# A change to a kernel

A Trainium2 kernel in raw Bass. Each change is traced through the code before it is run; then its result is given, and at the end why.

## The inputs

From the reference program:

~~~python
kernel_name = 'mk_xattn_ffn_d1_seqx_r4_7d3f17'
~~~

The reference program's inputs, by name, type and shape:

~~~text
x: float32 [2, 512, 1024]
ctx_4096: float32 [2, 1024, 1024]
L0_xattn_Wq: float32 [1024, 4096]
L0_xattn_Wk: float32 [1024, 1024]
L0_xattn_Wv: float32 [1024, 1024]
L0_xattn_Wo: float32 [4096, 1024]
L0_xattn_q_norm_w: float32 [128]
L0_xattn_k_norm_w: float32 [128]
L0_ffn_A: float32 [64, 16, 1024]
L0_ffn_B: float32 [64, 1024, 16]
L0_ffn_Wr: float32 [64, 1024]
~~~

## The kernel

This version passes the check below. Parts that the changes do not touch are left out, as marked.

~~~python
import concourse.bass as bass
from concourse import mybir
from contextlib import ExitStack
F32 = mybir.dt.float32
F32R = mybir.dt.float32r
F16 = mybir.dt.float16
ACT = mybir.ActivationFunctionType
ALU = mybir.AluOpType
AX = mybir.AxisListType
P = 128
NB = 2
SQ = 512
SC = 1024
SK = SC + SQ
D = 1024
DC = D // P
HEADS = 32
KVH = 8
DH = 128
GRP = HEADS // KVH
QT = SQ // P
KT = SK // P
CW = 512
HPC = CW // DH
# ... lines 25 to 29 left out
GATE_SCALE = 32.0 / RANK
def split_matmul(nc, out, w_hi, w_lo, x_hi, x_lo, start, stop):
    nc.tensor.matmul(out, w_hi, x_hi, start=start, stop=False)
# ... lines 33 to 39 stand in the diff
    PIECE = DC * CTX_PIECE
    WROWS = PIECE // CW
    WP = DC // WROWS
    CP = SC // CTX_PIECE
    CT = SC // P
    RU = 6
    LAG_E = 3
    LO_PARTS = 2
    SPECIAL = 3
    SCALE = 2.0 ** 12
    TINY = 1e-30
    with ExitStack() as ctx:
        def sb(name, shape, dt=F32):
            return ctx.enter_context(nc.sbuf_tensor(name, shape, dt))
        def sem(name):
            return sems.enter_context(nc.semaphore(name))
# ... lines 56 to 59 left out
        kvx_hi = sb("kvx_hi", [P, DC, SQ], F32R)
        kvx_lo = sb("kvx_lo", [P, DC, SQ], F32R)
        w_hi = sb("w_hi", [P, 2, DC, CW], F32R)
        w_lo = sb("w_lo", [P, 2, DC, CW], F32R)
# ... lines 64 to 71 stand in the diff
        ss = sb("ss", [P, 2, 3, HPC])
        wn = sb("wn", [P, DH])
        wst = sb("wst", [P, 3])
        eps = sb("eps_a", [P, 2])
        ps_u = ctx.enter_context(nc.psum_tensor("ps_u", [P, RU, CW], F32))
# ... lines 77 to 86 left out
        s_unit = sem("a_unit")
        s_sq = sem("a_sq")
        s_ssum = sem("a_ssum")
        s_sqrt = sem("a_sqrt")
        s_rs = sem("a_rs")
        s_kn = sem("a_kn")
# ... lines 93 to 99 stand in the diff
        s_lnv = sem("a_lnv")
        s_lnq = sem("a_lnq")
        s_lnr = sem("a_lnr")
# ... lines 103 to 107 left out
        UNITS = []
# ... lines 109 to 118 left out
        NU = len(UNITS)
# ... lines 120 to 122 left out
        COLUMN = [0] * NCHUNK
        for b, kind, c, t, ch in UNITS:
            COLUMN[ch] = {"k": c, "v": NKV + c, "q": 2 * NKV + c}[kind]
        NORMED = [u for u in range(NU) if UNITS[u][1] != "v"]
# ... lines 127 to 132 stand in the diff
        SPREAD_AT = {2: 0, 4: 1, 7: 2, 9: 3, B1 - 2: 4, B1: 5, B1 + 3: 6, B1 + 5: 7}
        ITEMS = [("w", 0, 0, -1), ("c", 0, 0, -1), ("w", 0, 1, -1), ("c", 0, 1, 0), ("c", 0, 2, 1), ("c", 0, 3, 3),
                 ("w", 1, 0, 5), ("w", 1, 1, 6)]
        CTX_WITH = [2 * NKV + 1 + 2 * p for p in range(CP)]
# ... lines 137 to 141 left out
        SPLIT_AT = {}
# ... lines 143 to 151 left out
        def split_target(i):
            kind, n, p, _ = ITEMS[i]
# ... lines 154 to 163 left out
        def wait_split(eng, i):
            if i < SPECIAL:
                eng.wait_ge(s_flo, 2 * (i + 1))
            else:
                eng.wait_ge(s_lo, LO_PARTS * (i + 1 - SPECIAL))
# ... lines 169 to 177 stand in the diff
                if kind == "w":
                    src = w_view[:, p * WROWS:(p + 1) * WROWS, COLUMN[n] * CW:(COLUMN[n] + 1) * CW]
                else:
                    src = ctx_t[n].rearrange("(j p) t -> p j t", p=P)[:, :, p * CTX_PIECE:(p + 1) * CTX_PIECE]
                if i >= 2:
                    wait_split(sp, i - 2)
                sp.dma_start(stage[:, i % 2, :].rearrange("p (j n) -> p j n", j=src.shape[1]),
                             src).then_inc(s_stage[i % 2], 16)
# ... lines 186 to 196 left out
            for s in range(1, NU + 1):
# ... lines 198 to 201 left out
                if s - 1 in NTH:
                    n = NTH[s - 1]
                    sp.wait_ge(s_l16, n + 1)
                    if n >= 3:
# ... lines 206 to 211 stand in the diff
                        sp.wait_ge(sem, count)
                    for sem, count in stored([u for u in OUT if u < B1]):
                        sp.wait_ge(sem, count)
                    loads.first(sp)
        def gpsimd(pool):
            nc.gpsimd.memset(eps[:, 0:1], RMS_EPS / (SCALE * SCALE)).then_inc(s_eps, 1)
            nc.gpsimd.memset(eps[:, 1:2], LN_EPS).then_inc(s_eps, 1)
            nc.gpsimd.memset(ident[:, :], 0.0).then_inc(s_id, 1)
# ... lines 220 to 228 left out
        def tensor(pe):
            pe.wait_ge(s_id, 2)
            def product(u):
                b, kind, c, t, ch = UNITS[u]
                hi, lo, cols = tokens(t)
# ... lines 234 to 240 left out
                last.then_inc(s_unit, 1)
            for u in range(NU):
                b, kind, c, t, ch = UNITS[u]
# ... lines 244 to 246 left out
                    if t >= CT:
                        pe.wait_ge(s_xlo, 2 * (QT * b + t - CT + 1))
                if u >= RU:
# ... lines 250 to 255 stand in the diff
                    tt = SPREAD_AT[u]
                    pe.wait_ge(s_xn, tt + 1)
                    for e in range(2):
# ... lines 259 to 265 left out
        def scalar(act):
            for i, w in enumerate((q_norm, k_norm)):
                act.dma_start(kn[:, 0, i * DH:(i + 1) * DH], w.partition_broadcast(P)).then_inc(s_w, 16)
            def split_hi(i):
                kind, n, p, _ = ITEMS[i]
                hi, lo = split_target(i)
                act.wait_ge(s_stage[i % 2], 16 * (i // 2 + 1))
                if kind == "w" and n >= 2:
                    act.wait_ge(s_unit, FINAL[n - 2] + 1)
                if kind == "c" and n:
                    act.wait_ge(s_unit, CTX_LEFT + 1)
                for rws in cut(hi, 2):
                    nc.scalar.activation(hi[:, rws, :], raw_of(i, hi)[:, rws, :], ACT.Copy).then_inc(s_hi, 1)
            for i in range(SPECIAL):
# ... lines 280 to 291 stand in the diff
                heads = slice(c * HPC, (c + 1) * HPC)
                act.wait_ge(s_turn[n % 3], turned(n))
                for h in range(2):
                    place = k_s[heads, b, h, :, t * P:(t + 1) * P] if kind == "k" else \
# ... lines 296 to 313 stand in the diff
                early = [i for i in SPLIT_AT.get(s, []) if i < 2 * SPECIAL]
                for i in early:
                    split_hi(i)
                if s in NTH:
                    n = NTH[s]
                    act.wait_ge(s_unit, s + 1)
                    if n >= 2:
                        act.wait_ge(s_l16, n - 1)
                    nc.scalar.activation(kn[:, n % 2, :], ps_u[:, s % RU, :], ACT.Square).then_inc(s_sq, 1)
                if s - 1 in NTH:
                    n = NTH[s - 1]
                    act.wait_ge(s_kn, n + 1)
# ... lines 326 to 333 stand in the diff
                    n = NTH[s]
                    act.wait_ge(s_ssum, n + 1)
                    nc.scalar.activation(ss[:, n % 2, 1, :], ss[:, n % 2, 0, :], ACT.Sqrt, bias=eps[:, 0:1],
                                         scale=1.0 / (DH * SCALE * SCALE)).then_inc(s_sqrt, 1)
# ... lines 338 to 346 stand in the diff
                        act.wait_ge(s_unit, B1 - 2 * QT + tt + 1)
                    for e in range(2):
                        act.wait_ge(s_xtr, 2 * tt + e + 1)
                        nc.scalar.activation(
                            kvx_hi[:, e * HPC:(e + 1) * HPC, tt % QT * P:(tt % QT + 1) * P],
                            ps_x[:, e, :].rearrange("p (j t) -> p j t", j=HPC), ACT.Copy).then_inc(s_xhi, 1)
# ... lines 353 to 357 left out
        def vector(dve):
            for i in range(SPECIAL):
                hi, lo = split_target(i)
# ... lines 361 to 383 left out
            def normed(u):
# ... lines 385 to 388 left out
                if UNITS[u][1] == "q":
                    for h in range(HPC):
                        cols = slice(h * DH, (h + 1) * DH)
                        last = nc.vector.scalar_tensor_tensor(kn[:, n % 2, cols], ps_u[:, u % RU, cols],
                                                              ss[:, n % 2, 2, h:h + 1], wn[:, :], ALU.mult, ALU.mult)
                    last.then_inc(s_kn, 1)
                    return
                nc.vector.tensor_tensor(kn[:, n % 2, :].rearrange("p (h d) -> p h d", h=HPC),
# ... lines 397 to 407 stand in the diff
                    dve.wait_ge(s_hi, 2 * i + h + 1)
                    nc.vector.tensor_tensor(lo[:, rws, :], raw_of(i, hi)[:, rws, :], hi[:, rws, :].bitcast(F32),
                                            ALU.subtract).then_inc(s_lo, 1)
            LINKS = 2
            for s in range(NU + LAG_E):
                if s - 1 in NORM_AT:
                    tt = NORM_AT[s - 1]
                    dve.wait_ge(s_lnq, tt + 1)
                    nc.vector.reciprocal(ln_r[:, tt % 2, 1:2], ln_r[:, tt % 2, 0:1]).then_inc(s_lnr, 1)
                    dve.wait_ge(s_lnr, tt + 1)
                    nc.vector.tensor_scalar(xt[:, tt % 2, :], xt[:, tt % 2, :], ln_mv[:, tt % 2, 0:1],
                                            ln_r[:, tt % 2, 1:2], ALU.subtract, ALU.mult).then_inc(s_xn, 1)
                early = [i for i in SPLIT_AT.get(s, []) if i < 2 * SPECIAL]
                for i in early:
                    split_lo(i)
                if s in NTH:
                    variance(s)
# ... lines 425 to 431 stand in the diff
                if s in SPREAD_AT:
                    tt = SPREAD_AT[s]
                    for e in range(2):
                        dve.wait_ge(s_xhi, 2 * tt + e + 1)
                        dst = slice(tt % QT * P, (tt % QT + 1) * P)
                        nc.vector.tensor_tensor(
                            kvx_lo[:, e * HPC:(e + 1) * HPC, dst],
                            ps_x[:, e, :].rearrange("p (j t) -> p j t", j=HPC),
                            kvx_hi[:, e * HPC:(e + 1) * HPC, dst].bitcast(F32), ALU.subtract).then_inc(s_xlo, 1)
# ... lines 441 to 448 left out
    banks = {u % RU: OUT[u] + 1 for u in range(NU - RU, NU)}
    return stored(range(NU)), banks, (sync, gpsimd, tensor, scalar, vector)
class TokenNorm:
    NE = D // CW
    def __init__(self, nc, ctx, acc, y, ident):
        def sem(name):
            return ctx.enter_context(nc.semaphore(name))
        self.nc, self.acc, self.ident = nc, acc, ident
        self.y_hi = y[:, 0:DC * SQ].rearrange("p (j t) -> p j t", j=DC)
        self.y_lo = y[:, DC * SQ:2 * DC * SQ].rearrange("p (j t) -> p j t", j=DC)
        self.st = ctx.enter_context(nc.sbuf_tensor("n_st", [P, self.NE, 6], F32))
        self.mv = ctx.enter_context(nc.sbuf_tensor("n_mv", [P, 2], F32))
        self.r = ctx.enter_context(nc.sbuf_tensor("n_r", [P, 2], F32))
        self.s_link = sem("n_link")
        self.s_var = sem("n_var")
        self.s_root = sem("n_root")
        self.s_yn = sem("n_yn")
        self.s_xtr = sem("n_xtr")
        self.s_xhi = sem("n_xhi")
        self.s_xlo = sem("n_xlo")
    def norm_vector(self, dve, t, yn):
        nc, st, mv, r = self.nc, self.st, self.mv, self.r
# ... lines 471 to 505 left out
    def spread_vector(self, dve, t, banks):
        n = t % QT
        for e in range(self.NE):
            dve.wait_ge(self.s_xhi, self.NE * t + e + 1)
            rows, cols = slice(e * HPC, (e + 1) * HPC), slice(n * P, (n + 1) * P)
# ... lines 511 to 521 stand in the diff
        def take(arena, n):
            cuts[0] += n
            return arena[:, cuts[0] - n:cuts[0]]
# ... lines 525 to 534 stand in the diff
        self.k_s, self.v_s, self.q_s = k_s, v_s, q_s
# ... lines 536 to 541 stand in the diff
    def key(self, eng, g, b, c):
        eng.dma_start(self.k16[:, :, self.key_place(b, c), :],
                      self.k_s[bass.ds(g, 1), b, :, :, c * CW:(c + 1) * CW].rearrange("o l d t -> d (o l) t"))\
# ... lines 545 to 553 stand in the diff
            .then_inc(self.s_q[n % 2], 16)
    def first(self, eng):
        for c in range(self.NC):
            self.key(eng, 0, 0, c)
        for n in range(2):
# ... lines 559 to 565 stand in the diff
    TOPS = BODY // NCH
    HALF = BODY // NB
    LAG_S = 12
    LAG_MAX = LAG_S + 1
    LAG_EXP = LAG_S + 3
    LAG_HI = LAG_S + 4
# ... lines 572 to 579 stand in the diff
    UNIT = HALF // N_WO
    PARTS = (3, 3, 2, 2, 2)
    PACKED = 5
    WHALF = D // 2
    WO_FROM = (GRP - 1) * KT + LAG_OLO + 2
    W_LEAD = 3
    SCALE = 2.0 ** 15
    V_CHUNK = loads.VT
    with ExitStack() as ctx:
        def sb(name, shape, dt=F32):
# ... lines 590 to 597 stand in the diff
        w_raw = sb("w_raw", [P, CW])[:, :]
        oraw = sb("oraw", [P, SQ])[:, :]
        pt16 = sb("pt16", [P, 2, 2 * KT, SQ], F16)
        mx = small[:, 0:2 * NCH].rearrange("p (r c) -> p r c", r=2)
# ... lines 602 to 608 left out
        ps_o = ctx.enter_context(nc.psum_tensor("ps_o", [P, SQ], F32))
        ps_m = ctx.enter_context(nc.psum_tensor("ps_m", [P, CW], F32))
        s_acc = sem("b_acc")
        s_carry = sem("b_carry")
# ... lines 613 to 620 left out
        s_rs = sem("b_rs")
        s_ri = sem("b_ri")
        s_hi = sem("b_hi")
# ... lines 624 to 631 stand in the diff
        s_olo = sem("b_olo")
        s_wo = sem("b_wo")
        s_add = sem("b_add")
# ... lines 635 to 637 left out
        def exists(k, y):
            return not (isinstance(k, int) and (k == 0 and y < 0 or k == KVH and y >= 0))
        def tiles(k, y):
            return k * BODY + (BODY + y + 1)
        def tops(k, t, each=1):
            return k * (each * TOPS) + each * (TOPS + t + 1)
        def turned(k, t):
            return k * (8 * TOPS) + (8 * TOPS + 16 * (t // 2 + 1))
        def heads(k, n):
            return k * HB + (HB + n + 1)
        def units(k, v):
# ... lines 649 to 658 left out
        for b in range(NB):
            for u in range(N_WO):
                for c in range(len(PARTS)):
                    raw = WO_FROM + b * HALF + u * UNIT + c
# ... lines 663 to 683 left out
        yn = pt16[:, 0, 0:8, :].rearrange("p t q -> p (t q)").bitcast(F32).rearrange("p (r d) -> p r d", r=2)
        def last_units(k):
            return isinstance(k, int) and k == KVH
        def alternate(k, b):
# ... lines 688 to 695 stand in the diff
        def w_piece(k, s, ahead=0):
            for raw, i in W_AT.items():
                if (raw - ahead) % BODY == s:
                    back = (raw - ahead) // BODY
# ... lines 700 to 702 left out
        def stores_done(eng):
            for sem, count in stores:
                eng.wait_ge(sem, count)
        def sync(sp):
            sp.sem_inc(s_wst, 32 * GRP)
            for r in range(2):
                sp.sem_inc(s_thi[r], 8 * TOPS)
# ... lines 710 to 716 stand in the diff
                sp.dma_start(pt16[:, n % 2, half * KT:(half + 1) * KT, i * P:(i + 1) * P],
                             p16[:, t % 2, half, :], transpose=True).then_inc(done[t % 2], 16)
            def fetch(k, s):
                first = isinstance(k, int) and k == 0
                n = s // KT
                if exists(k, s) and s % KT == 5 and not (first and n < 2):
                    sp.wait_ge(s_score, tiles(k, (n - 1) * KT - 1))
                    loads.query(sp, k, n)
                for b in range(NB):
# ... lines 726 to 728 left out
                    if s == start + 2:
                        sp.wait_ge(s_score, tiles(k, start - HALF - 1))
                        loads.key(sp, k, b, 0)
                    if s == start + LAG_S - 1:
                        for c in range(1, NCH):
# ... lines 734 to 742 stand in the diff
                    sp.wait_ge(s_wlo, splits(k, i - 1 - back * 2 * GRP))
                    sp.dma_start(w_raw, wo[bass.ds(k * (GRP * DH) + (h * DH - back * GRP * DH), DH),
                                            half * WHALF:(half + 1) * WHALF]).then_inc(s_wst, 16)
            def run(k):
                for s in slots(k):
# ... lines 748 to 752 left out
                    if t is not None:
                        turn(k, t, 1, s_lo, s_tlo)
            stores_done(sp)
            sp.dma_start(acc[:, :, :], x.rearrange("(t p) d -> p t d", p=P)).then_inc(s_acc, 16)
# ... lines 757 to 788 stand in the diff
                        pool.wait_ge(s_ohi, heads(k, n))
                        nc.gpsimd.tensor_tensor(o_lo[:, b, h, :], oraw, o_hi(b, h).bitcast(F32),
                                                ALU.subtract).then_inc(s_olo, 1)
                    if w_piece(k, s):
                        back, i = w_piece(k, s)
                        half, h = divmod(i, GRP)
                        cols = slice(half * WHALF, (half + 1) * WHALF)
                        pool.wait_ge(s_wst, k * (32 * GRP) + 32 * GRP * (1 - back) + 16 * (i + 1))
                        pool.wait_ge(s_wo, units(k, (N_WO + GRP - 1 if half == 0 else NB * N_WO - 1)
# ... lines 798 to 807 left out
        def tensor(pe):
# ... lines 809 to 811 left out
            def run(k):
                for s in slots(k):
                    y = s - LAG_S
                    if exists(k, y):
# ... lines 816 to 818 left out
                        b, r = n % HB // GRP, n % 2
                        if e == 0:
                            pe.wait_ge(loads.s_q[r], k * (8 * HB) + 16 * (n // 2 + 1))
                        if i == 0 and n % GRP == 0:
# ... lines 823 to 828 stand in the diff
                                     k16[:, 0, kc, :], k16[:, 1, kc, :], True, True).then_inc(s_score, 1)
                    if wo_part(k, s):
                        v, b, u, z0, z1 = wo_part(k, s)
                        if z0 == 0:
                            if u == 0:
                                pe.wait_ge(s_olo, heads(k, v // N_WO * GRP + GRP - 1))
                            if b == 0 and u % GRP == 0:
                                back = 0 if v >= 0 else 1
                                pe.wait_ge(s_wlo, splits(k, u + GRP - 1 - back * 2 * GRP))
# ... lines 838 to 849 left out
                    y = s - LAG_V
                    if exists(k, y):
# ... lines 852 to 865 stand in the diff
            for k in range(1, KVH + 1):
                run(k)
        def scalar(act):
            act.sem_inc(s_exp, TOPS)
            act.sem_inc(s_rs, TOPS)
            act.sem_inc(s_hi, 2 * TOPS)
            act.sem_inc(s_oraw, HB)
            act.sem_inc(s_ohi, HB)
            nc.scalar.activation(first_exp, ident[:, 0:1], ACT.Exp)
            nc.scalar.activation(exp_scale, score_scale, ACT.Copy, scale=-1.0).then_inc(s_esc, 1)
            act.wait_ge(s_esc, 1)
            def run(k):
                for s in slots(k):
                    n = at(k, s, LAG_O)
                    if n is not None:
# ... lines 881 to 887 stand in the diff
                        whole = ps_s[:, t % 2, :, :].rearrange("p c q -> p (c q)")
                        nc.scalar.activation(whole, whole, ACT.Exp, bias=nm[:, t % 2:t % 2 + 1],
                                             scale=exp_scale, accum_out=rs[:, t % 2, 0:1]).then_inc(s_exp, 1)
# ... lines 891 to 894 left out
                    if t is not None:
                        act.wait_ge(s_ri, tops(k, t))
                        act.wait_ge(s_thi[t % 2], turned(k, t - 2))
                        for part in (slice(0, 1), slice(1, NCH)):
                            nc.scalar.activation(p16[:, t % 2, 0, part.start * CW:part.stop * CW],
                                                 ps_s[:, t % 2, part, :].rearrange("p c q -> p (c q)"), ACT.Copy,
                                                 scale=ri[:, t % 2:t % 2 + 1]).then_inc(s_hi, 1)
                    n = at(k, s, LAG_O)
                    if n is not None:
                        b, h = n % HB // GRP, n % GRP
                        if h == 0:
# ... lines 906 to 919 stand in the diff
                        norm.spread_scalar(act, SPREAD_AT[s], ps_s[:, 0, 0:2, :])
            run(0)
            for k in range(1, KVH + 1):
                run(k)
        def vector(dve):
            dve.sem_inc(s_max, NCH * TOPS)
            dve.sem_inc(s_nm, TOPS)
            dve.sem_inc(s_ri, TOPS)
            dve.sem_inc(s_lo, 2 * TOPS)
            dve.sem_inc(s_add, NB * N_WO)
            def low(k, t, part):
                nc.vector.scalar_tensor_tensor(
                    p16[:, t % 2, 1, part.start * CW:part.stop * CW],
                    ps_s[:, t % 2, part, :].rearrange("p c q -> p (c q)"), ri[:, t % 2:t % 2 + 1],
                    p16[:, t % 2, 0, part.start * CW:part.stop * CW], ALU.mult, ALU.subtract).then_inc(s_lo, 1)
            def largest(k, t, i):
                dve.wait_ge(s_score, tiles(k, t * NCH + i))
                nc.vector.reduce_max(mx[:, t % 2, i:i + 1], ps_s[:, t % 2, chunks(t // QT, t % QT)[i], :], AX.X)\
# ... lines 938 to 943 stand in the diff
                    if t is not None:
                        dve.wait_ge(s_rs, tops(k, t))
                        nc.vector.reciprocal(ri[:, t % 2:t % 2 + 1], rs[:, t % 2, 1:2]).then_inc(s_ri, 1)
                    if ahead is not None:
                        largest(k, ahead, 1)
                    if t is not None:
                        dve.wait_ge(s_hi, tops(k, t, 2) - 1)
                        dve.wait_ge(s_tlo[t % 2], turned(k, t - 2))
# ... lines 952 to 960 left out
                    if ahead is not None:
                        largest(k, ahead, 2)
                        dve.wait_ge(s_max, tops(k, ahead, NCH))
                        dve.wait_ge(s_exp, tops(k, ahead - 2))
                        nc.vector.tensor_scalar(nmx[:, ahead % 2, :], mx[:, ahead % 2, :], score_scale, None, ALU.mult,
                                                ALU.min, accum_out=nm[:, ahead % 2:ahead % 2 + 1]).then_inc(s_nm, 1)
                    if t is not None:
                        dve.wait_ge(s_hi, tops(k, t, 2))
# ... lines 969 to 975 stand in the diff
                        norm.spread_vector(dve, SPREAD_AT[s], ps_s[:, 0, 0:2, :])
            run(0)
            for k in range(1, KVH + 1):
                run(k)
    return sync, gpsimd, tensor, scalar, vector
def experts(nc, a_t, b_r, acc, ident, stage, hgw, arena_b, norm, s_wr, out):
    TOP = 8
# ... lines 983 to 985 left out
    NE = D // CW
    NV = QT * NE
    with ExitStack() as ctx:
        def sb(name, shape, dt=F32):
            return ctx.enter_context(nc.sbuf_tensor(name, shape, dt))
        def sem(name):
            return ctx.enter_context(nc.semaphore(name))
# ... lines 993 to 1039 left out
        ITEMS = [(b, m) for b in range(NB) for m in range(MC)]
        STEPS = [("r", 0, 0), ("s", 0, 0)]
# ... lines 1042 to 1060 left out
        def _(pool):
            for i, (b, m) in enumerate(ITEMS):
                pool.wait_ge(s_stage[i % 2], 16 * (i // 2 + 1))
                raw = stage[:, i % 2, :]
                hi, lo = (half[:, m % 2, :, :].rearrange("p j n -> p (j n)") for half in (a_hi, a_lo))
# ... lines 1066 to 1170 left out
        def _(dve):
# ... lines 1172 to 1179 left out
            for kind, b, n in STEPS:
# ... lines 1181 to 1216 left out
                elif kind == "h":
                    if n > 0:
# ... lines 1219 to 1229 left out
                        if b == 0:
                            dve.wait_ge(s_bhi, m + 1)
                            nc.vector.tensor_tensor(b_lo[:, m, :], yn[:, m % 2, :],
                                                    b_hi[:, m, :].bitcast(F32), ALU.subtract).then_inc(s_blo, 1)
                elif kind == "y":
                    q = b * NV + n
                    dve.wait_ge(s_y, q + 1)
                    part = acc[:, b * QT + n // NE, n % NE * CW:(n % NE + 1) * CW]
                    nc.vector.tensor_tensor(part, part, ps_y[:, n % 2, :], ALU.add).then_inc(s_ot, 1)
def cross_attention_and_experts(nc, x, ctx_t, w_kvq, q_norm, k_norm, wo, a_t, b_r, wr_t, out):
# ... lines 1240 to 1252 stand in the diff
        stage = rows[:, 0:2 * D].rearrange("p (r d) -> p r d", r=2)
        p16 = rows[:, :].bitcast(F16).rearrange("p (r h t) -> p r h t", r=2, h=2)
# ... lines 1255 to 1269 stand in the diff
                def _(sp):
                    first[0](sp)
                    second[0](sp)
# ... lines 1273 to 1311 left out
~~~

## The check

Each version is built for the chip and then run in the instruction-level simulator with its race detector on. The run must end, and the outputs must be finite and agree with the reference within bounds. A version can fail by a data race, a semaphore race, a deadlock, NaN or inf, wrong values, a read of memory that it has not written, or a refusal by the build. The simulator fills memory that was never written with NaN and refuses most reads of bytes that still belong to an earlier tile.

## Change 1, to the kernel above

~~~diff
--- before.py
+++ after.py
@@ -33,7 +33,7 @@
     nc.tensor.matmul(out, w_hi, x_lo, start=False, stop=False)
     return nc.tensor.matmul(out, w_lo, x_hi, start=False, stop=stop)
 def projections(nc, sems, x, ctx_t, w_kvq, q_norm, k_norm, ident, rows, arena_a, arena_b, loads, s_st, k_s, v_s, q_s,
-                score_scale):
+                score_scale, spread):
     NKV = KVH // HPC
     NQC = HEADS // HPC
     CTX_PIECE = 256
@@ -64,8 +64,9 @@
         stage = sb("stage_a", [P, 2, PIECE])
         kn = sb("kn", [P, 2, CW])
         t16 = sb("t16", [P, 3, 2 * HPC, P], F16)
-        e_hi = sb("e_hi", [P, 2, CW], F32R)
-        e_lo = sb("e_lo", [P, 2, CW], F32R)
+        e_v = sb("e_v", [P, 2, CW])
+        vm = sb("vm", [P, NB * NKV * KT])
+        spread.all[0] = sb("vx_all0", [P, P])[:, :]
         ln_st = sb("ln_st_a", [P, 2, 2, 6])
         ln_mv = sb("ln_mv_a", [P, 2, 2])
         ln_r = sb("ln_r_a", [P, 2, 2])
@@ -93,7 +94,7 @@
         s_h16 = sem("a_h16")
         s_l16 = sem("a_l16")
         s_turn = [sem(f"a_turn{r}") for r in range(3)]
-        s_ehi = sem("a_ehi")
+        s_ehi = loads.s_ehi
         s_kq = [sem(f"a_kq{r}") for r in range(3)]
         s_elo = loads.s_elo
         s_dv = sem("a_dv")
@@ -127,6 +128,7 @@
         NTH = {u: n for n, u in enumerate(NORMED)}
         OUT = {u: n for n, u in enumerate(u for u in range(NU) if UNITS[u][1] == "v")}
         B1 = NU // NB
+        V0_END = max(u for u in OUT if u < B1)
         CTX_LEFT = max(u for u in range(B1) if UNITS[u][3] < CT)
         ARENA_LEFT = max(u for u in range(NU) if UNITS[u][3] < CT)
         NORM_AT = {0: 0, 2: 1, 5: 2, 7: 3, B1 - 6: 4, B1 - 4: 5, B1 + 1: 6, B1 + 3: 7}
@@ -169,9 +171,9 @@
         def turned(n):
             return 16 * (n // 3 + 1)
         def stored(units):
-            sems_of = [(s_kq, NTH), (s_st, OUT)]
-            return [(sem, 32 * sum(1 for u in units if u in order and order[u] % len(ring) == r))
-                    for ring, order in sems_of for r, sem in enumerate(ring) if any(u in order for u in units)]
+            sems_of = [(s_kq, NTH, 32), (s_st, OUT, 16)]
+            return [(sem, each * sum(1 for u in units if u in order and order[u] % len(ring) == r))
+                    for ring, order, each in sems_of for r, sem in enumerate(ring) if any(u in order for u in units)]
         def sync(sp):
             def load(i):
                 kind, n, p, _ = ITEMS[i]
@@ -206,6 +208,10 @@
                         sp.wait_ge(s_kq[n % 3], 32 * (n // 3))
                     sp.dma_start(t16[:, n % 3, :, :], n16[:, n % 2, :, :].rearrange("p h c -> p (h c)"),
                                  transpose=True).then_inc(s_turn[n % 3], 16)
+                if s == V0_END + 3:
+                    spread.to_dram(sp, 0)
+                if s == V0_END + 6:
+                    spread.from_dram(sp, 0)
                 if s == ARENA_LEFT + 1:
                     sp.wait_ge(s_unit, ARENA_LEFT + 1)
                     for sem, count in stored(NTH):
@@ -250,6 +256,7 @@
                     if u - RU in NTH:
                         pe.wait_ge(s_kn, NTH[u - RU] + 1)
                     else:
+                        pe.wait_ge(s_ehi, OUT[u - RU] + 1)
                         pe.wait_ge(s_elo, OUT[u - RU] + 1)
                 product(u)
                 if u in SPREAD_AT:
@@ -280,12 +287,16 @@
                 split_hi(i)
             def place_free(o):
                 if o >= 2:
-                    act.wait_ge(s_st[o % 2], 32 * (o // 2))
-            def out_hi(u):
+                    act.wait_ge(s_st[o % 2], 16 * (o // 2))
+            def out(u):
+                b, kind, c, t, ch = UNITS[u]
                 o = OUT[u]
                 place_free(o)
                 act.wait_ge(s_unit, u + 1)
-                nc.scalar.activation(e_hi[:, o % 2, :], ps_u[:, u % RU, :], ACT.Copy).then_inc(s_ehi, 1)
+                nc.scalar.activation(e_v[:, o % 2, :], ps_u[:, u % RU, :], ACT.Copy).then_inc(s_ehi, 1)
+                act.wait_ge(s_ehi, o + 1)
+                act.dma_start(v_s[c * HPC:(c + 1) * HPC, b, :, t, :].rearrange("h p d -> p h d"),
+                              e_v[:, o % 2, :].rearrange("p (h n) -> p h n", h=HPC)).then_inc(s_st[o % 2], 16)
             def store_turned(u):
                 b, kind, c, t, ch = UNITS[u]
                 n = NTH[u]
@@ -296,18 +307,6 @@
                         q_s[heads, b, h, :, (t - CT) * P:(t - CT + 1) * P]
                     act.dma_start(place.rearrange("h d t -> d h t"), t16[:, n % 3, h * HPC:(h + 1) * HPC, :])\
                         .then_inc(s_kq[n % 3], 16)
-            def store(u, lo):
-                b, kind, c, t, ch = UNITS[u]
-                o = OUT[u]
-                place = v_s[lo][c * HPC:(c + 1) * HPC, b, :, t, :].rearrange("h p d -> p h d")
-                if lo:
-                    act.wait_ge(s_elo, o + 1)
-                    src = e_lo
-                else:
-                    act.wait_ge(s_ehi, o + 1)
-                    src = e_hi
-                act.dma_start(place, src[:, o % 2, :].bitcast(F32).rearrange("p (h n) -> p h n", h=HPC))\
-                    .then_inc(s_st[o % 2], 16)
             act.wait_ge(s_eps, 2)
             act.wait_ge(s_wqs, 1)
             for s in range(NU + LAG_E + 1):
@@ -326,8 +325,6 @@
                     if n >= 2:
                         act.wait_ge(s_turn[(n - 2) % 3], turned(n - 2))
                     nc.scalar.activation(n16[:, n % 2, 0, :], kn[:, n % 2, :], ACT.Copy).then_inc(s_h16, 1)
-                if s - 1 in OUT:
-                    store(s - 1, 1)
                 if s - LAG_E in NTH:
                     store_turned(s - LAG_E)
                 if s in NTH:
@@ -338,9 +335,8 @@
                 for i in SPLIT_AT.get(s, []):
                     if i not in early:
                         split_hi(i)
-                if s < NU and s not in NTH:
-                    out_hi(s)
-                    store(s, 0)
+                if s in OUT:
+                    out(s)
                 if s in SPREAD_AT:
                     tt = SPREAD_AT[s]
                     if tt >= QT:
@@ -397,11 +393,16 @@
                                         ps_u[:, u % RU, :].rearrange("p (h d) -> p h d", h=HPC),
                                         ss[:, n % 2, 2, :].rearrange("p (h a) -> p h a", a=1).to_broadcast([P, HPC, DH]),
                                         ALU.mult).then_inc(s_kn, 1)
-            def out_lo(u):
+            def largest(u):
                 o = OUT[u]
                 dve.wait_ge(s_ehi, o + 1)
-                nc.vector.tensor_tensor(e_lo[:, o % 2, :], ps_u[:, u % RU, :], e_hi[:, o % 2, :].bitcast(F32),
-                                        ALU.subtract).then_inc(s_elo, 1)
+                nc.vector.tensor_reduce(vm[:, o:o + 1], ps_u[:, u % RU, :], AX.X, ALU.max, apply_absolute_value=True)\
+                    .then_inc(s_elo, 1)
+            def batch_largest(b):
+                n = NKV * KT
+                dve.wait_ge(s_elo, (b + 1) * n)
+                nc.vector.tensor_reduce(spread.vx[:, b:b + 1], vm[:, b * n:(b + 1) * n], AX.X, ALU.max)\
+                    .then_inc(spread.s_vx, 1)
             def split_lo(i):
                 hi, lo = split_target(i)
                 for h, rws in enumerate(cut(hi, 2)):
@@ -425,7 +426,13 @@
                 if s in NTH:
                     normed(s)
                 elif s < NU:
-                    out_lo(s)
+                    largest(s)
+                if s == V0_END:
+                    batch_largest(0)
+                if s == V0_END + 8:
+                    spread.scales(dve, 0)
+                if s == NU - 1:
+                    batch_largest(1)
                 for i in SPLIT_AT.get(s, []):
                     if i not in early:
                         split_lo(i)
@@ -511,11 +518,49 @@
             self.nc.vector.tensor_tensor(self.y_lo[:, rows, cols],
                                          banks[:, e, :].rearrange("p (j t) -> p j t", j=HPC),
                                          self.y_hi[:, rows, cols].bitcast(F32), ALU.subtract).then_inc(self.s_xlo, 1)
+class Spread:
+    TOP = 2.0 ** 14
+    TINY = 1e-30
+    STEPS = 5
+    def __init__(self, nc, ctx, out_scale):
+        def sem(name):
+            return ctx.enter_context(nc.semaphore(name))
+        self.nc, self.out_scale = nc, out_scale
+        self.v_x = nc.dram_tensor("v_x", (NB, P), F32, kind="Internal").ap()
+        self.vx = ctx.enter_context(nc.sbuf_tensor("vx", [P, NB], F32))
+        self.all = [None] * NB
+        self.st = ctx.enter_context(nc.sbuf_tensor("vx_st", [P, NB, 3], F32))
+        self.vr = ctx.enter_context(nc.sbuf_tensor("vr", [P, NB], F32))
+        self.vo = ctx.enter_context(nc.sbuf_tensor("vo", [P, NB], F32))
+        self.s_vx = sem("v_vx")
+        self.s_down = sem("v_down")
+        self.s_up = sem("v_up")
+        self.s_step = sem("v_step")
+    def to_dram(self, sp, b):
+        sp.wait_ge(self.s_vx, b + 1)
+        sp.dma_start(self.v_x[b].rearrange("(p o) -> p o", o=1), self.vx[:, b:b + 1]).then_inc(self.s_down, 16)
+    def from_dram(self, sp, b):
+        sp.wait_ge(self.s_down, 16 * (b + 1))
+        sp.dma_start(self.all[b], self.v_x[b].partition_broadcast(P)).then_inc(self.s_up, 16)
+    def scales(self, dve, b):
+        v, st, done = self.nc.vector, self.st, b * self.STEPS
+        dve.wait_ge(self.s_up, 16 * (b + 1))
+        v.tensor_reduce(st[:, b, 0:1], self.all[b], AX.X, ALU.max).then_inc(self.s_step, 1)
+        dve.wait_ge(self.s_step, done + 1)
+        v.tensor_scalar(st[:, b, 1:2], st[:, b, 0:1], self.TINY, None, ALU.max).then_inc(self.s_step, 1)
+        dve.wait_ge(self.s_step, done + 2)
+        v.reciprocal(st[:, b, 2:3], st[:, b, 1:2]).then_inc(self.s_step, 1)
+        v.tensor_scalar(self.vo[:, b:b + 1], st[:, b, 1:2], self.out_scale / self.TOP, None, ALU.mult)\
+            .then_inc(self.s_step, 1)
+        dve.wait_ge(self.s_step, done + 4)
+        v.tensor_scalar(self.vr[:, b:b + 1], st[:, b, 2:3], self.TOP, None, ALU.mult).then_inc(self.s_step, 1)
+    def ready(self, eng, b):
+        eng.wait_ge(self.s_step, (b + 1) * self.STEPS)
 class Loads:
     VT = 4
     NV = KT // VT
     NC = SK // CW
-    def __init__(self, nc, ctx, kq16, vp, arena_b, k_s, v_s, q_s):
+    def __init__(self, nc, ctx, kq16, v16, v_raw, arena_b, k_s, v_s, q_s):
         def sem(name):
             return ctx.enter_context(nc.semaphore(name))
         cuts = [0]
@@ -525,10 +570,8 @@
         nk = 2 * (self.NC + 1) * CW
         self.k16 = kq16[:, 0:nk].rearrange("p (l c t) -> p l c t", l=2, t=CW)
         self.q16 = kq16[:, nk:nk + 4 * SQ].rearrange("p (r l q) -> p r l q", r=2, l=2)
-        self.v_hi = take(vp, KT * DH).rearrange("p (t d) -> p t d", t=KT)
-        self.v_lo = take(vp, KT * DH).rearrange("p (t d) -> p t d", t=KT)
-        self.pt_hi = take(vp, 2 * SQ).rearrange("p (r q) -> p r q", r=2)
-        self.pt_lo = take(vp, 2 * SQ).rearrange("p (r q) -> p r q", r=2)
+        self.v16 = v16[:, :].rearrange("p (b l t d) -> p b l t d", b=NB, l=2, t=KT)
+        self.v_raw = v_raw[:, :].rearrange("p (t d) -> p t d", t=KT)
         cuts[0] = 0
         self.o_lo = take(arena_b, NB * GRP * SQ).rearrange("p (b h q) -> p b h q", b=NB, h=GRP)
         self.o_first = take(arena_b, 2 * SQ).rearrange("p (h q) -> p h q", h=2)
@@ -536,6 +579,7 @@
         self.s_k = [sem(f"l_k{c}") for c in range(self.NC)]
         self.s_v = [sem(f"l_v{m}") for m in range(self.NV)]
         self.s_q = [sem(f"l_q{r}") for r in range(2)]
+        self.s_ehi = sem("a_ehi")
         self.s_elo = sem("a_elo")
     def key_place(self, b, c):
         return b if c == 0 else c + 1
@@ -545,9 +589,9 @@
             .then_inc(self.s_k[c], 16)
     def value(self, eng, g, b, m):
         tiles = slice(m * self.VT, (m + 1) * self.VT)
-        for dst, src in zip((self.v_hi, self.v_lo), self.v_s):
-            eng.dma_start(dst[:, tiles, :].rearrange("p t d -> p (t d)").bitcast(F32),
-                          src[bass.ds(g, 1), b, :, tiles, :].rearrange("o p t d -> p (o t d)")).then_inc(self.s_v[m], 16)
+        eng.dma_start(self.v_raw[:, tiles, :].rearrange("p t d -> p (t d)"),
+                      self.v_s[bass.ds(g, 1), b, :, tiles, :].rearrange("o p t d -> p (o t d)"))\
+            .then_inc(self.s_v[m], 16)
     def query(self, eng, g, n):
         eng.dma_start(self.q16[:, n % 2, :, :],
                       self.q_s[bass.ds(g * GRP + n % GRP, 1), n // GRP, :, :, :].rearrange("o l d t -> d (o l) t"))\
@@ -559,7 +603,7 @@
             self.query(eng, 0, n)
         for m in range(self.NV):
             self.value(eng, 0, 0, m)
-def attention(nc, sems, stores, banks, small, score_scale, loads, wo, x, wr_t, acc, ident, p16, stage, hgw, norm, s_wr):
+def attention(nc, sems, stores, banks, small, score_scale, spread, loads, wo, x, wr_t, acc, ident, p16, stage, hgw, norm, s_wr):
     NCH = SK // CW
     HB = NB * GRP
     BODY = HB * KT
@@ -572,8 +616,9 @@
     LAG_LO = LAG_S + 4
     LAG_THI = LAG_S + 5
     LAG_TLO = LAG_S + 6
-    LAG_C = LAG_S + 18
-    LAG_V = LAG_S + 19
+    LAG_V = LAG_S + 18
+    LAG_CONV = LAG_V - KT
+    LAG_RAW = LAG_CONV - KT
     LAG_O = LAG_V + KT
     LAG_OLO = LAG_O + 1
     N_WO = QT * (D // CW)
@@ -590,8 +635,7 @@
             return ctx.enter_context(nc.sbuf_tensor(name, shape, dt))
         def sem(name):
             return sems.enter_context(nc.semaphore(name))
-        k16, q16, v_hi, v_lo = loads.k16, loads.q16, loads.v_hi, loads.v_lo
-        pt_hi, pt_lo, o_lo = loads.pt_hi, loads.pt_lo, loads.o_lo
+        k16, q16, v16, v_raw, o_lo = loads.k16, loads.q16, loads.v16, loads.v_raw, loads.o_lo
         wo_hi = sb("wo_hi", [P, GRP, D], F32R)
         wo_lo = sb("wo_lo", [P, GRP, D], F32R)
         o_rest = sb("o_rest", [P, NB * GRP - 2, SQ], F32R)
@@ -624,8 +668,9 @@
         s_lo = sem("b_lo")
         s_thi = [sem("b_thi0"), sem("b_thi1")]
         s_tlo = [sem("b_tlo0"), sem("b_tlo1")]
-        s_chi = sem("b_chi")
-        s_clo = sem("b_clo")
+        s_vsc = sem("b_vsc")
+        s_vhi = sem("b_vhi")
+        s_vlo = sem("b_vlo")
         s_pv = sem("b_pv")
         s_oraw = sem("b_oraw")
         s_ohi = sem("b_ohi")
@@ -688,8 +733,8 @@
             return last_units(k) and b == NB - 1
         def wo_bank(k, b, u):
             return ps_o[:, :] if alternate(k, b) and u % 2 else ps_m[:, :]
-        def shared(k, y):
-            return last_units(k) and y >= -KT
+        def values(k, b, m):
+            return (k * NB + b) * loads.NV + m + 1
         def slots(k):
             return range(LAST + 1 if last_units(k) else BODY)
         W_AT = {WO_FROM - 23 + UNIT * i: i for i in range(2 * GRP)}
@@ -710,7 +755,7 @@
                 sp.sem_inc(s_tlo[r], 8 * TOPS)
             def turn(k, t, half, ready, done):
                 n, i = t // QT, t % QT
-                sp.wait_ge((s_chi, s_clo)[half], tiles(k, (n - 2) * KT + KT - 1))
+                sp.wait_ge(s_pv, tiles(k, (n - 2) * KT + KT - 1))
                 sp.sem_inc(s_carry, 1)
                 sp.wait_ge(ready, tops(k, t, 2))
                 sp.sem_inc(s_carry, 1)
@@ -734,9 +779,13 @@
                             sp.wait_ge(s_score, tiles(k, start - NCH + c - 1))
                             loads.key(sp, k, b, c)
                     for m in range(loads.NV):
-                        if s == start + LAG_V - KT + (m + 1) * V_CHUNK + (0, 2, 1)[m]:
-                            sp.wait_ge(s_pv, tiles(k, start - KT + (m + 1) * V_CHUNK - 1))
+                        if s == start + LAG_RAW + m * V_CHUNK:
+                            sp.wait_ge(s_vlo, values(k, b, m) - loads.NV)
                             loads.value(sp, k, b, m)
+                if isinstance(k, int) and k == 0 and s == 2:
+                    spread.to_dram(sp, 1)
+                if isinstance(k, int) and k == 0 and s == 8:
+                    spread.from_dram(sp, 1)
                 if w_piece(k, s, W_LEAD):
                     back, i = w_piece(k, s, W_LEAD)
                     half, h = divmod(i, GRP)
@@ -757,32 +806,36 @@
             run(0)
             for k in range(1, KVH + 1):
                 run(k)
-            sp.wait_ge(s_clo, tiles(KVH, -1))
+            for t in (-2, -1):
+                sp.wait_ge(s_thi[t % 2], turned(KVH, t))
+                sp.wait_ge(s_tlo[t % 2], turned(KVH, t))
             sp.dma_start(hgw[:, 0, :].rearrange("p (j n) -> p j n", j=DC),
                          wr_t.rearrange("(j p) n -> p j n", p=P)).then_inc(s_wr, 16)
         def gpsimd(pool):
             pool.sem_inc(s_wlo, 2 * GRP)
             pool.sem_inc(s_whi, 2 * GRP)
-            pool.sem_inc(s_chi, BODY)
-            pool.sem_inc(s_clo, BODY)
             pool.sem_inc(s_olo, HB)
             stores_done(pool)
             def run(k):
                 for s in slots(k):
-                    y = s - LAG_C
-                    if exists(k, y):
-                        n, j = y // KT, y % KT
-                        if j == 0:
-                            for t in range(n * QT + QT - 2, n * QT + QT):
-                                pool.wait_ge(s_thi[t % 2], turned(k, t))
-                                pool.wait_ge(s_tlo[t % 2], turned(k, t))
-                        pool.wait_ge(s_pv, tiles(k, y - 2))
-                        pool.sem_inc(s_carry, 1)
-                        if not shared(k, y):
-                            nc.gpsimd.tensor_scalar(pt_hi[:, y % 2, :], pt16[:, n % 2, j, :], 1.0, 1.0,
-                                                    ALU.mult, ALU.mult).then_inc(s_chi, 1)
-                        nc.gpsimd.tensor_scalar(pt_lo[:, y % 2, :], pt16[:, n % 2, KT + j, :], 1.0, 1.0,
-                                                ALU.mult, ALU.mult).then_inc(s_clo, 1)
+                    for b in range(NB):
+                        m, rest = divmod(s - b * HALF - LAG_CONV, V_CHUNK)
+                        if rest or m not in range(loads.NV) or not exists(k, b * HALF):
+                            continue
+                        chunk = slice(m * V_CHUNK, (m + 1) * V_CHUNK)
+                        raw = v_raw[:, chunk, :].rearrange("p t d -> p (t d)")
+                        hi, lo = (v16[:, b, h, chunk, :].rearrange("p t d -> p (t d)") for h in range(2))
+                        if k == 0 and m == 0:
+                            spread.ready(pool, b)
+                        pool.wait_ge(loads.s_v[m], 16 * (k * NB + b + 1))
+                        if k > 0:
+                            pool.wait_ge(s_pv, tiles(k, (b + 1) * HALF - BODY - 1))
+                        nc.gpsimd.tensor_scalar(raw, raw, spread.vr[:, b:b + 1], 1.0, ALU.mult, ALU.mult)\
+                            .then_inc(s_vsc, 1)
+                        pool.wait_ge(s_vsc, values(k, b, m))
+                        nc.gpsimd.tensor_scalar(hi, raw, 1.0, 1.0, ALU.mult, ALU.mult).then_inc(s_vhi, 1)
+                        pool.wait_ge(s_vhi, values(k, b, m))
+                        nc.gpsimd.tensor_tensor(lo, raw, hi, ALU.subtract).then_inc(s_vlo, 1)
                     n = at(k, s, LAG_OLO)
                     if n is not None:
                         b, h = n % HB // GRP, n % GRP
@@ -823,6 +876,7 @@
                             pe.wait_ge(loads.s_k[c], k * (16 * NB) + 16 * (n // GRP + 1))
                         pe.wait_ge(s_lo, tops(k, t - 2, 2) - (1 if c == 0 else 0))
                         if isinstance(k, int) and k == 0 and t < 2:
+                            pe.wait_ge(loads.s_ehi, banks[t * NCH + c])
                             pe.wait_ge(loads.s_elo, banks[t * NCH + c])
                         kc, qs = loads.key_place(b, c), slice(i * P, (i + 1) * P)
                         split_matmul(nc, ps_s[:, t % 2, c, :], q16[:, r, 0, qs], q16[:, r, 1, qs],
@@ -852,14 +906,14 @@
                         n, j = y // KT, y % KT
                         b = n % HB // GRP
                         if n % GRP == 0 and j % V_CHUNK == 0:
-                            pe.wait_ge(loads.s_v[j // V_CHUNK], k * (32 * NB) + 32 * (n // GRP + 1))
+                            pe.wait_ge(s_vlo, values(k, b, j // V_CHUNK))
                         if j == 0:
                             pe.wait_ge(s_oraw, heads(k, n - 1))
-                        pe.wait_ge(s_clo, tiles(k, y))
-                        if shared(k, y):
-                            pe.wait_ge(s_chi, tiles(k, y))
-                        split_matmul(nc, ps_o[:, :], v_hi[:, j, :], v_lo[:, j, :],
-                                     pt_hi[:, y % 2, :], pt_lo[:, y % 2, :], j == 0, j == KT - 1).then_inc(s_pv, 1)
+                            for t in range(n * QT + QT - 2, n * QT + QT):
+                                pe.wait_ge(s_thi[t % 2], turned(k, t))
+                                pe.wait_ge(s_tlo[t % 2], turned(k, t))
+                        split_matmul(nc, ps_o[:, :], v16[:, b, 0, j, :], v16[:, b, 1, j, :], pt16[:, n % 2, j, :],
+                                     pt16[:, n % 2, KT + j, :], j == 0, j == KT - 1).then_inc(s_pv, 1)
                     if last_units(k) and s in SPREAD_AT:
                         norm.spread_tensor(pe, SPREAD_AT[s], yn, ps_s[:, 0, 0:2, :])
             run(0)
@@ -881,7 +935,9 @@
                         b, h = n % HB // GRP, n % GRP
                         act.wait_ge(s_pv, tiles(k, n * KT + KT - 1))
                         act.wait_ge(s_olo, heads(k, n - 1))
-                        nc.scalar.activation(oraw, ps_o[:, :], ACT.Copy, scale=1.0 / SCALE).then_inc(s_oraw, 1)
+                        if k == 0 and h == 0:
+                            spread.ready(act, b)
+                        nc.scalar.activation(oraw, ps_o[:, :], ACT.Copy, scale=spread.vo[:, b:b + 1]).then_inc(s_oraw, 1)
                     t = at(k, s, LAG_EXP, NCH)
                     if t is not None:
                         act.wait_ge(s_nm, tops(k, t))
@@ -906,14 +962,6 @@
                             act.wait_ge(s_wo, units(k, n // GRP * N_WO + N_WO - 1 - NB * N_WO))
                         act.wait_ge(s_oraw, heads(k, n))
                         nc.scalar.activation(o_hi(b, h), oraw, ACT.Copy).then_inc(s_ohi, 1)
-                    y = s - LAG_C
-                    if exists(k, y) and shared(k, y):
-                        n, j = y // KT, y % KT
-                        if j == 0:
-                            for t in range(n * QT + QT - 2, n * QT + QT):
-                                act.wait_ge(s_thi[t % 2], turned(k, t))
-                        act.wait_ge(s_pv, tiles(k, y - 2))
-                        nc.scalar.activation(pt_hi[:, y % 2, :], pt16[:, n % 2, j, :], ACT.Copy).then_inc(s_chi, 1)
                     if last_units(k) and s in NORM_AT:
                         norm.norm_scalar(act, NORM_AT[s])
                     if last_units(k) and s in SPREAD_AT:
@@ -938,6 +986,8 @@
                     .then_inc(s_max, 1)
             def run(k):
                 for s in slots(k):
+                    if k == 0 and s == 2 * KT + 4:
+                        spread.scales(dve, 1)
                     t, ahead = at(k, s, LAG_LO, NCH), at(k, s, LAG_MAX, NCH)
                     if ahead is not None:
                         largest(k, ahead, 0)
@@ -969,7 +1019,7 @@
                         low(k, t, slice(1, NCH))
                     if last_units(k) and s in NORM_AT:
                         if NORM_AT[s] == 0:
-                            dve.wait_ge(s_clo, tiles(k, -KT - 1))
+                            dve.wait_ge(s_pv, tiles(k, -KT - 1))
                             dve.wait_ge(s_add, units(k, -N_WO - 1))
                         norm.norm_vector(dve, NORM_AT[s], yn)
                     if last_units(k) and s in SPREAD_AT:
@@ -1240,13 +1290,15 @@
     x_rows = x.rearrange("b s d -> (b s) d")
     out_rows = out.rearrange("b s d -> (b s) d")
     k_s = nc.dram_tensor("k_s", (KVH, NB, 2, P, SK), F16, kind="Internal").ap()
-    v_s = [nc.dram_tensor(n, (KVH, NB, P, KT, DH), F32, kind="Internal").ap() for n in ("v_hi_s", "v_lo_s")]
+    v_s = nc.dram_tensor("v_s", (KVH, NB, P, KT, DH), F32, kind="Internal").ap()
     q_s = nc.dram_tensor("q_s", (HEADS, NB, 2, P, SQ), F16, kind="Internal").ap()
     with ExitStack() as outer:
         ident = outer.enter_context(nc.sbuf_tensor("ident", [P, P], F32))
         with ExitStack() as early:
             kq16 = early.enter_context(nc.sbuf_tensor("kq16", [P, 2 * (SK // CW + 1) * CW + 4 * SQ], F16))
-            vp = early.enter_context(nc.sbuf_tensor("vp", [P, 2 * KT * DH + 4 * SQ], F32R))
+            v16 = early.enter_context(nc.sbuf_tensor("v16", [P, NB * 2 * KT * DH], F16))
+            v_raw = early.enter_context(nc.sbuf_tensor("v_raw", [P, KT * DH], F32))
+            vx_all = early.enter_context(nc.sbuf_tensor("vx_all1", [P, P], F32))
         arena_a = outer.enter_context(nc.sbuf_tensor("arena_a", [P, DC * SC], F32R))
         arena_b = outer.enter_context(nc.sbuf_tensor("arena_b", [P, DC * SC], F32R))
         rows = outer.enter_context(nc.sbuf_tensor("rows", [P, 2 * SK], F32))
@@ -1255,15 +1307,18 @@
         small = outer.enter_context(nc.sbuf_tensor("small", [P, 24], F32))
         s_st = [outer.enter_context(nc.semaphore(n)) for n in ("a_st0", "a_st1")]
         score_scale = small[:, 15:16]
-        loads = Loads(nc, outer, kq16, vp, arena_b, k_s, v_s, q_s)
+        spread = Spread(nc, outer, 2.0 ** -15)
+        spread.all[1] = vx_all[:, :]
+        loads = Loads(nc, outer, kq16, v16, v_raw, arena_b, k_s, v_s, q_s)
         stores, banks, first = projections(nc, outer, x_rows, ctx_t, w_kvq, q_norm, k_norm, ident, rows, arena_a,
-                                           arena_b, loads, s_st, k_s, v_s, q_s, score_scale)
+                                           arena_b, loads, s_st, k_s, v_s, q_s, score_scale,
+                                           spread)
         with ExitStack() as ctx:
             acc = ctx.enter_context(nc.sbuf_tensor("acc", [P, NB * QT, D], F32))
             hgw = rows[:, 2 * D:3 * D].rearrange("p (r q) -> p r q", r=2)
             norm = TokenNorm(nc, ctx, acc, arena_a, ident)
             s_wr = ctx.enter_context(nc.semaphore("c_wr"))
-            second = attention(nc, outer, stores, banks, small, score_scale, loads, wo, x_rows, wr_t, acc, ident, p16,
+            second = attention(nc, outer, stores, banks, small, score_scale, spread, loads, wo, x_rows, wr_t, acc, ident, p16,
                                stage, hgw, norm, s_wr)
             with nc.Block() as block:
                 @block.sync
~~~

### Trace

1. Diff, in order.
 - `projections` gains `spread`.
 - `e_hi`/`e_lo` become `e_v`, `vm` [P,48] and `vx_all0` [P,128].
 - `a_ehi` moves into `Loads`. `V0_END` is new. `stored` counts 16 per V store.
 - SP gains `to_dram`/`from_dram` at `V0_END + 3` and `+ 6`.
 - PE waits on both `s_ehi` and `s_elo`.
 - ACT `out` replaces `out_hi` and `store`. DVE `largest`, `batch_largest` and `scales` replace `out_lo`.
 - Class `Spread` is new. `Loads` gets `v16` and `v_raw`; `value` becomes one DMA.
 - Attention: `LAG_V` goes from 31 to 30. `s_chi`/`s_clo` go; `s_vsc`, `s_vhi`, `s_vlo` arrive. Pool converts V, PE reads `pt16` directly, and ACT scales by `vo`.
 - DRAM `v_s` is one F32 tensor. The `early` region is re-cut.

2. Does the re-cut early region fit under `arena_a`? The old one was `kq16` 6144·2 = 12288 B plus `vp` 5120·4 = 20480 B, exactly the 32768 B of `arena_a`. The new one is 12288 + 12288 (`v16`) + 6144 (`v_raw`) + 512 = 31232 B. It fits. The only loads before the arena is free would be those of `loads.first`, which follow `sp.wait_ge(s_unit, ARENA_LEFT + 1)`; `vx_all1` is loaded in attention. Batch 0 uses `vx_all0` outside the arena.

3. Space: phase A trades 8192 B for 4096 + 192 + 512. The attention phase, visible tensors: arenas 65536, rows 12288, acc 32768, wo 32768, o_rest 12288, w_raw and oraw 4096, pt16 49152, ident 512, small 96, norm 64, which is 209568 B, plus 48 B for `Spread` (128 if padded to 32 each). The limit is about 208 KiB, so about 3 KiB remains. Lines 602 to 608 are left out; the visible growth is tiny.

4. V evacuation. ACT copies bank u%6 to `e_v`, and DVE `largest` waits `s_ehi >= o+1` before reading the bank, so the two engines do not meet there. PE reuse waits on both semaphores. `place_free`: o=2 waits 16 on ring 0, o=3 waits 16 on ring 1, o=47 waits 16·23 = 368. The DMA follows `act.wait_ge(s_ehi, o + 1)`. Batch 0 has 24 V units, so `stored` waits 192 per ring, and the next store on a ring cannot be issued before that count. The switch to 16 matches one DMA per unit.

5. Maxima. `largest` writes `vm[:, o]`; `batch_largest(0)` waits `s_elo` 24 and reads 0..23. `batch_largest(1)` at s=159 comes after `largest(159)` in the body and waits 48. Both write separate columns of `vx`.

6. Could `scales(dve, 0)` deadlock? DVE at `V0_END + 8` waits `s_up` 16. SP gets there at its step `V0_END + 6`, having waited for `s_l16` of unit `V0_END + 5`. That unit's `normed` runs in DVE slot +5 and ACT's high half at +6. The slot that issues the low half is in left-out lines; ACT's store at lag 3 suggests no later than slot +7. SP's load placement is also unprinted. No printed line closes a cycle.

7. `scales` itself: 5 increments; each dependent op waits 1, 2, 4; `vo` and the reciprocal both precede wait 4. For batch 1 they are 6, 7, 9, and ready is 10. The DRAM round trip is ordered by `s_down`. Every operand is SBUF [P,1] or a legal immediate.

8. Attention loads and conversion, BODY 96, HALF 48: `LAG_CONV` 18, `LAG_RAW` 6. SP loads at s = 6, 10, 14 and 54, 58, 62; Pool converts at 18, 22, 26 and 66, 70, 74; PE starts at 30 and 78. For k=0, b=1, m=0 SP waits `s_vlo` 4−3 = 1, the conversion of the previous tenant of that chunk. Pool then waits `s_v[0]` 32. For k=1, b=0 SP waits 7−3 = 4. The skip of k=0, b=0 sits in left-out lines, as the old count 32·(n//GRP+1) also needed.

9. Is `v16[b]` overwritten while read? For k>0 Pool waits `s_pv` of y=(b+1)·48−97: y=−49 for b=0, the last tile of that batch one group earlier; y=−1 for b=1. Both match. Pool's three ops are chained by `s_vsc` and `s_vhi`, which the Trainium skill requires between dependent Pool instructions in case another core's partitions are read.

10. Removed Pool copy: its waits were both transposes and `s_pv`; PE waited on its `s_clo`. PE now waits `s_thi`/`s_tlo` for t=4n+2, 4n+3 at j=0; earlier turns on each ring finish first because p16 reuse waits for them. Slot overwrite: `turn` waits `s_pv` of head n−2's last tile. At n=0 that is y=−13, value 84, met by the initial credit the old `tiles(k, y - 2)` wait also relied on. At n=2, value 108: head 0 is done. The PE's V slot for that is 12n+17, and it needs turns of slots no later than that minus 2, so no cycle forms.

11. Last group: V matmuls run at s up to 29 with y from −30, so n is −3 to −1 and no `s_vlo` wait is owed. `yn` overlays ring 0 of `pt16`; DVE waits `s_pv` of y=−KT−1, the end of head −2, the ring-0 head. `hgw` overlays `p16`; SP waits 8·256+256 = 2304 on all four turn semaphores, the full total. `y` overlays `v16`: the first spread write follows PE transposes, whose slots are unprinted, but the same bytes held V before and V now ends a slot sooner.

12. Do `vm` and `vx_all0` race with the attention tensor laid over them? They lie deep in the phase-A stack, likely under `pt16`. Its transposes follow SP's `s_vx` wait of 2 and DVE's later `s_lo`, which come after those reads.

13. Numbers: V·2^14/max in fp16 with low part; P·2^15 as before; `vo` = max·2^-15/2^14 undoes both. fp16 never exceeds 2^14 for V, and TINY blocks division by zero. ACT's `ready(act, b)` falls at n=0 (slot 42) and n=4 (slot 90), both inside k=0, so `vo` is ordered for both batches. DVE's `scales(1)` at slot 28 needs SP slots 2 and 8 only.

14. Weighing: no race, stale read or wrong scale is found. The riskiest new access is PE reading `pt16` while transposes refill it, closed by `sp.wait_ge(s_pv, tiles(k, (n - 2) * KT + KT - 1))`. Residual risk is a deadlock at `scales(dve, 0)` through unprinted lines, or a build refusal. The forecast is a pass.

Verdict before the run: it passes the check (chance of passing: 78 in 100).

### Result

The version passed the check. It also gave the right result on a Trainium2 chip.

## Why change 1 passed

A near version failed with a data race:

~~~text
PsumBankConflict: PSUM bank conflict (core 0): Activation READ(ps_u) and the earlier DVE READ(ps_u) both use PSUM bank 0, partitions 0-31, and nothing orders them: the earlier instruction is DVE instruction #129 and engine Activation is only synchronized with DVE instructions through #126.
Prior Instruction I-20836 : DVE TensorReduce wait:S[a_unit]>=25 out=[dt.float32@vm_set:[[48, 128], [1, 1]]] in=[dt.float32@ps_u_set:[[3072, 128], [1, 512]]] op=AluOpType.max axis=AxisListType.X apply_absolute_value=True  update:S[a_elo]++1
[cut]
~~~

From that version to this one:

~~~diff
--- before.py
+++ after.py
@@ -396,5 +396,5 @@
             def largest(u):
                 o = OUT[u]
-                dve.wait_ge(s_unit, u + 1)
+                dve.wait_ge(s_ehi, o + 1)
                 nc.vector.tensor_reduce(vm[:, o:o + 1], ps_u[:, u % RU, :], AX.X, ALU.max, apply_absolute_value=True)\
                     .then_inc(s_elo, 1)
~~~

The easiest place to break is V evacuation. ACT's `out` and DVE's `largest` both read `ps_u[:, u % RU, :]`, and no data passes between them any more: the old `out_lo` needed `e_hi`, but `largest` does not need `e_v`.

What still orders them is `dve.wait_ge(s_ehi, o + 1)`. The copy to `e_v` increments `s_ehi` on completion, so the reduction starts after ACT has left the bank. PE's waits on `s_ehi` and `s_elo` then guard the bank's reuse.

The near version waited `s_unit, u + 1` instead. That shows only that the matmuls are done, which is also what ACT waits for. Its message names the DVE TensorReduce with `wait:S[a_unit]>=25`: u = 24, and 24 % 6 = 0, the reported bank 0. ACT knew DVE only through #126, while the reduction is #129. The message names an Activation read of `ps_u`, but its instruction line is cut; it is likely the copy of the same unit.

The rule comes from the message and from the Trainium skill's PSUM page: two engines must not use one bank and quadrant at once, and a ScalarE read with a VectorE read counts. The skill reports that this raises a collision on the chip; no chip run of the near version is shown.

The trace in hindsight. Step 4 decided it: it names `s_ehi >= o+1` as what keeps DVE out of the bank while ACT reads it, the line the near version lacks.

Step 7 is false in "Every operand is SBUF [P,1] or a legal immediate": the first reduction reads `self.all[b]`, 128 by 128. Its step counts, 5 and 10, recount correctly.

The result settles step 6's doubt about a deadlock at `scales(dve, 0)` and step 3's about space. Step 6 rested on left-out lines and took unit `V0_END + 5` as normed. Step 3 did not see lines 602 to 608. Step 10's credit on `s_pv` and step 11's spread slots were not printed, and step 12's placement under `pt16` was a guess.

To carry over. When a change removes the data one engine took from another but both still read the same PSUM bank, check that a semaphore still orders the two reads; a shared wait on the matmul does not.
